# A change to a kernel

A Trainium2 kernel in raw Bass. Each change is traced through the code before it is run; then its result is given, and at the end why.

## The inputs

From the reference program:

~~~python
kernel_name = 'mk_adaln_ffn_d1_seqx_r8_f92179'
_drawn_inputs = setup_inputs
def setup_inputs(seed: int=0):
    np.random.seed(seed)
    _w = jnp.asarray
    def _rec_inputs():
        import jax
        import jax.numpy as jnp
        _rk = jax.random.key(seed)
        x = 7.22e-05 + 1 * jax.random.normal(jax.random.fold_in(_rk, 1), (16, 128, 256), jnp.float32)
        _lenS = 128 - jax.random.randint(jax.random.fold_in(_rk, 7), (16,), 0, max(1, 128 // 4) + 1, jnp.int32)
        _lenS2 = 128 - jax.random.randint(jax.random.fold_in(_rk, 8), (16,), 0, max(1, 128 // 4) + 1, jnp.int32)
        cond_2048 = jax.random.bernoulli(jax.random.fold_in(_rk, 11), 0.5063, (16, 256)).astype(jnp.float32)
        return (x, cond_2048)
    x, cond_2048 = _rec_inputs()
    def _L0_cond_setup():
        import jax, jax.numpy as jnp
        import numpy as np
        NH = 8
        NEG = -1e+30
        key = jax.random.key(seed)
        k1, k2, k3, k4 = jax.random.split(key, 4)
        B, D, T = (4, 128, 256)
        x = jax.random.normal(k1, (B, D, T), dtype=jnp.float32)
        mask = jax.random.randint(k2, (B, T), 0, 2).astype(jnp.float32)
        lim = float(np.sqrt(6.0 / (D + D)))
        Wq = jax.random.uniform(k3, (D, D), dtype=jnp.float32, minval=-lim, maxval=lim)
        Wo = jax.random.uniform(k4, (D, D), dtype=jnp.float32, minval=-lim, maxval=lim)
        return {'x': x, 'mask': mask, 'Wq': Wq, 'Wo': Wo}
    _L0_cond_all = _L0_cond_setup()
    _L0_cond_in = {k: v for k, v in _L0_cond_all.items() if k in ('Wq', 'Wo')}
    del _L0_cond_all
    def _L0_ffn_setup():
        import jax, jax.numpy as jnp
        import numpy as np
        B, S, H, I, E = (2, 256, 256, 176, 8)
        TOP_K = 2
        key = jax.random.key(seed)
        k0, k1, k2, k3, k4 = jax.random.split(key, 5)
        scale = float(np.sqrt(2.0 / (H + I)))
        return {'hidden_states': jax.random.normal(k0, (B, S, H), dtype=jnp.float32), 'router_w': jax.random.normal(k1, (E, H), dtype=jnp.float32) * H ** (-0.5), 'gate_w': jax.random.normal(k2, (E, I, H), dtype=jnp.float32) * scale, 'up_w': jax.random.normal(k3, (E, I, H), dtype=jnp.float32) * scale, 'down_w': jax.random.normal(k4, (E, H, I), dtype=jnp.float32) * scale}
    _L0_ffn_all = _L0_ffn_setup()
    _L0_ffn_in = {k: v for k, v in _L0_ffn_all.items() if k in ('router_w', 'gate_w', 'up_w', 'down_w')}
    del _L0_ffn_all
    return {'x': x, 'cond_2048': cond_2048, 'L0_cond_Wq': _L0_cond_in['Wq'], 'L0_cond_Wo': _L0_cond_in['Wo'], 'L0_ffn_router_w': _L0_ffn_in['router_w'], 'L0_ffn_gate_w': _L0_ffn_in['gate_w'], 'L0_ffn_up_w': _L0_ffn_in['up_w'], 'L0_ffn_down_w': _L0_ffn_in['down_w']}
def setup_inputs(seed=0):
    import zlib
    import numpy as np
    out = dict(_drawn_inputs(seed))
    spreads = {}
    factors = {}
    for name, (base, spread) in spreads.items():
        noise = np.random.default_rng([zlib.crc32(name.encode()), seed]).standard_normal(out[name].shape)
        drawn = base * np.exp(spread * noise) if base else spread * noise
        out[name] = jnp.asarray(drawn.astype(out[name].dtype))
    for name, factor in factors.items():
        out[name] = (out[name] * factor).astype(out[name].dtype)
    return out
~~~

## The kernel

This version passes the check below. Parts that the changes do not touch are left out, as marked.

~~~python
from contextlib import ExitStack
import numpy as np
import concourse.bass as bass
from concourse import mybir
F32 = mybir.dt.float32
BF16 = mybir.dt.bfloat16
I32 = mybir.dt.int32
U32 = mybir.dt.uint32
ALU = mybir.AluOpType
ACT = mybir.ActivationFunctionType
AX = mybir.AxisListType
P = 128
NEG = -1e30
NH = 8
DK = P // NH
RING = 3
SRING = 6
LEFT = [0, 1, 2, 0, 1, 0]
RIGHT = [0, 0, 0, 1, 1, 2]
LEFT_RUNS = [(0, 0, 3), (3, 0, 2), (5, 0, 1)]
RIGHT_RUNS = [(0, 0, -3), (3, 1, -2), (5, 2, 1)]
ROW_MASK = len(LEFT) * DK
ROW_MAX = ROW_MASK + 1
ROWS1 = ROW_MASK + 1
ROWS2 = ROW_MAX + 2
STACK_DMAS = len(LEFT_RUNS) + len(RIGHT_RUNS) + 1
def adaln_ffn(nc, x, cond, wqT, woT, routerT, guT, dnT, out):
    B, D, T = x.shape
    E = routerT.shape[1]
    I2 = guT.shape[2]
    I = I2 // 2
    IR = I - P
    NT = T // P
    VC = 2 * DK
    HG = P // VC
    TOK = B * D
    SLOT_TILES = TOK // P + E - 1
    NS = SLOT_TILES
    assert D == P and NT == 2 and B == 16
    ctx = ExitStack()
    with ctx:
        def sb(name, shape, dt=F32):
            return ctx.enter_context(nc.sbuf_tensor(name, shape, dt))
        def sem(name):
            return ctx.enter_context(nc.semaphore(name))
        def sems(name, n):
            return [sem(f"{name}{i}") for i in range(n)]
        bank = [ctx.enter_context(nc.psum_tensor(f"bank{i}", [P, 512], F32)) for i in range(8)]
        parts_dram = [nc.dram_tensor(f"parts_dram{r}", [2, 3, P, T], BF16, kind="Internal").ap() for r in range(RING)]
        mask_dram = nc.dram_tensor("mask_dram", [B, 2, NH, T], BF16, kind="Internal").ap()
        rows_dram = nc.dram_tensor("rows_dram", [TOK, 2 * T], F32, kind="Internal").ap()
        ident = sb("ident", [P, P])
        ident_b = sb("ident_b", [P, P], BF16)
        before = sb("before", [P, P], BF16)
        ones_b = sb("ones_b", [P, P], BF16)
        iota_p = sb("iota_p", [P, 1])
        iota_col = sb("iota_col", [P, P])
        iota_col_b = sb("iota_col_b", [P, P], BF16)
        iota_e = sb("iota_e", [P, B, E])
        iota_b = sb("iota_b", [P, B, NS], BF16)
        iota_s = sb("iota_s", [P, B, NS])
        fill = sb("fill", [P, E, B])
        tile_e = sb("tile_e", [1, NS, E])
        wq_sb = sb("wq_sb", [P, P])
        wo_sb = sb("wo_sb", [P, P])
        rt_sb = sb("rt_sb", [P, NT, E])
        gu_sb = sb("gu_sb", [P, NT, E, I2])
        dn_sb = sb("dn_sb", [P, E, T])
        dn2_sb = sb("dn2_sb", [IR, E, T])
        cond_sb = sb("cond_sb", [B, T])
        mask2 = sb("mask2", [B, 2, T], BF16)
        cond_all = sb("cond_all", [P, B, T])
        x_sb = sb("x_sb", [P, B, T])
        q_sb = sb("q_sb", [P, RING, T])
        rest = sb("rest", [P, T])
# ... lines 76 to 93 left out
        first = sb("first", [P, B])
# ... lines 95 to 124 left out
        gotT = sb("gotT", [P, 2, NT, P])
        silu = sb("silu", [P, 2, I])
        act_sb = sb("act_sb", [P, 2, I])
        actT = sb("actT", [P, 2, NT, P])
        y_sb = [sb(f"y_sb{r}", [P, T]) for r in range(SRING)]
        consts_made = sem("consts_made")
        iotas_made = sem("iotas_made")
        rows_made = sem("rows_made")
        cond_in = sem("cond_in")
        cond_all_in = sem("cond_all_in")
        weights_in = sem("weights_in")
        router_in = sem("router_in")
        experts_in = sem("experts_in")
        x_first_in = sem("x_first_in")
        x_rest_in = sem("x_rest_in")
        bias_made = sem("bias_made")
        mask_out = sem("mask_out")
        x_out = sem("x_out")
        q_done = sem("q_done")
        q_copied = sem("q_copied")
        parts_step = sem("parts_step")
        parts_made = sem("parts_made")
        parts_out = sems("parts_out", RING)
        stack_in = sems("stack_in", RING)
        vt_done = sem("vt_done")
        vt_copied = sem("vt_copied")
# ... lines 151 to 155 left out
        neg_copied = sem("neg_copied")
        max_in = sems("max_in", 2)
        s2_done = sem("s2_done")
        exp_done = sem("exp_done")
# ... lines 160 to 167 left out
        h_copied = sem("h_copied")
        h_out = sems("h_out", RING)
        hT_done = sem("hT_done")
        hT_copied = sem("hT_copied")
# ... lines 172 to 181 left out
        routed = sem("routed")
        got_in = sems("got_in", SRING)
        g_turned = sem("g_turned")
        g_copied = sem("g_copied")
# ... lines 186 to 191 left out
        y_done = sem("y_done")
        y_out = sems("y_out", SRING)
        class Step:
            def __init__(self, c, j, n, items, peeled):
                self.c, self.j, self.n, self.items, self.peeled = c, j, n, items, peeled
            def has(self, d):
                return not self.peeled or 0 <= self.c + d < self.items
            def first(self, d, k):
                return self.peeled and self.c + d < k
            def at(self, d, times=1, plus=0):
                if self.peeled:
                    return times * (self.c + d) + plus
                return self.j * (self.n * times) + (times * (self.c + d) + plus)
            def slot(self, d):
                return (self.c + d) % self.n
            def use(self, d, times=1, plus=0):
                k = times * ((self.c + d) // self.n) + plus
                return k if self.peeled else self.j * times + k
        def run_steps(eng, step, n, items, first, loops, last):
            for c in range(first):
                step(Step(c, 0, n, items, True))
            with eng.Fori(0, loops) as j:
                for u in range(n):
                    step(Step(first + u, j, n, items, False))
            for c in range(first + n * loops, last):
                step(Step(c, 0, n, items, True))
        def attention_steps(eng, step):
            run_steps(eng, step, RING, B, 2, 4, B + 2)
        def expert_steps(eng, step):
            run_steps(eng, step, SRING, NS, 4, 3, NS + 3)
        block = ctx.enter_context(nc.Block())
        @block.gpsimd
        def _(pool):
            g = nc.gpsimd
            n_waits = [0]
            def wait_step(semaphore, value):
                pool.wait_ge(semaphore, value)
                if not isinstance(value, int):
                    n_waits[0] += 1
                    g.tensor_tensor(idle[:, n_waits[0]:n_waits[0] + 1], one_e[0:1, 0:1], one_e[0:1, 0:1], ALU.add)
            g.memset(ident[:, :], 0.0).then_inc(consts_made, 1)
            g.memset(before[:, :], 1.0).then_inc(consts_made, 1)
            g.memset(ones_b[:, :], 1.0).then_inc(consts_made, 1)
            pool.wait_ge(consts_made, 3)
            g.affine_select(out=ident[:, :], in_=ident[:, :], compare_op=ALU.not_equal, fill=1.0, base=0,
                            pattern=[[-1, P]], channel_multiplier=1).then_inc(consts_made, 1)
            g.affine_select(out=before[:, :], in_=before[:, :], compare_op=ALU.is_gt, fill=0.0, base=0,
                            pattern=[[1, P]], channel_multiplier=-1).then_inc(consts_made, 1)
            pool.wait_ge(consts_made, 5)
            g.tensor_copy(ident_b[:, :], ident[:, :]).then_inc(consts_made, 1)
            g.memset(one_e[:, :], 1.0).then_inc(consts_made, 1)
            pool.wait_ge(consts_made, 7)
            pool.wait_ge(cond_all_in, 32)
            def make_parts(st, d):
                k, pt = st.slot(d), parts[:, st.slot(d)]
                wait_step(q_copied, st.at(d, 1, 1))
                if not st.first(d, RING):
                    wait_step(parts_out[k], st.use(d, 16))
                g.tensor_copy(pt[:, 0, 0, :], q_sb[:, k, :]).then_inc(parts_step, 1)
                wait_step(parts_step, st.at(d, 3, 1))
                g.tensor_tensor(rest[:, :], q_sb[:, k, :], pt[:, 0, 0, :], ALU.subtract).then_inc(parts_step, 1)
                wait_step(parts_step, st.at(d, 3, 2))
                g.tensor_copy(pt[:, 0, 1, :], rest[:, :]).then_inc(parts_step, 1)
                wait_step(parts_step, st.at(d, 3, 3))
                g.tensor_tensor(pt[:, 0, 2, :], rest[:, :], pt[:, 0, 1, :], ALU.subtract).then_inc(parts_made, 1)
                wait_step(parts_made, st.at(d, 4, 1))
                b = st.at(d)
                mask = cond_all[:, bass.ds(b, 1), :].rearrange("p o t -> p (o t)")
                for p in range(3):
                    g.tensor_tensor(pt[:, 1, p, :], pt[:, 0, p, :], mask, ALU.mult).then_inc(parts_made, 1)
            make_parts(Step(0, 0, RING, B, True), 0)
            make_parts(Step(1, 0, RING, B, True), 0)
            def step(st):
                if st.has(2):
                    make_parts(st, 2)
            attention_steps(pool, step)
            def iota(ap, pattern, base=0, per_partition=0):
                g.iota(ap, pattern, base=base, channel_multiplier=per_partition,
                       allow_small_or_imprecise_dtypes=True).then_inc(iotas_made, 1)
            iota(iota_p[:, :], [[0, 1]], 0, 1)
            iota(iota_col_b[:, :], [[1, P]])
            iota(iota_e[:, :, :], [[0, B], [1, E]], -E)
            iota(iota_b[:, :, :], [[1, B], [0, NS]])
            iota(iota_s[:, :, :], [[0, B], [1, NS]])
            iota(fill[:, :, :], [[0, E], [P, B]])
            iota(tile_e[:, :, :], [[1, NS], [0, E]])
            for k in range(RING):
                pool.wait_ge(h_out[k], 16 * len(range(k, B, RING)))
            pool.wait_ge(x_out, 16)
            pool.wait_ge(take_made, 1)
            out_rows = out.rearrange("b d t -> (b d) t")
            for n in range(NS + SRING):
                c, m = n % SRING, n - SRING
                if m >= 0:
                    pool.wait_ge(y_done, m + 1)
                    if m == 0:
                        pool.wait_ge(routed, 1)
                    g.indirect_dma_start(out_rows, bass.IndirectOffsetOnAxis(ap=put_i[:, m:m + 1], axis=0),
                                         y_sb[c][:, :], None, bounds_check=TOK - 1,
                                         oob_is_err=False).then_inc(y_out[c], 16)
                if n < NS:
                    g.indirect_dma_start(got[c][:, :], None, rows_dram[:, :],
                                         bass.IndirectOffsetOnAxis(ap=take_i[:, n:n + 1], axis=0)).then_inc(got_in[c], 16)
            for c in range(SRING):
                pool.wait_ge(y_out[c], 16 * len(range(c, NS, SRING)))
        @block.sync
        def _(sp):
            sp.dma_start(wq_sb[:, :], wqT).then_inc(weights_in, 16)
            sp.dma_start(x_sb[:, 0:2, :], x[0:2].rearrange("b d t -> d b t")).then_inc(x_first_in, 16)
            sp.dma_start(cond_sb[:, :], cond).then_inc(cond_in, 16)
            def load_cond(a, b):
                sp.dma_start(cond_all[:, a:b, :].rearrange("p b t -> p (b t)"),
                             cond[a:b, :].rearrange("(o b) t -> o (b t)", o=1).to_broadcast([P, (b - a) * T])).then_inc(cond_all_in, 16)
            load_cond(0, 2)
            sp.wait_ge(bias_made, 2)
            for side in range(2):
                sp.dma_start(mask_dram[:, side, :, :],
                             mask2[:, side:side + 1, :].to_broadcast([B, NH, T])).then_inc(mask_out, 16)
            load_cond(2, B)
            sp.dma_start(x_sb[:, 2:4, :], x[2:4].rearrange("b d t -> d b t")).then_inc(x_rest_in, 16)
            sp.dma_start(x_sb[:, 4:B, :], x[4:B].rearrange("b d t -> d b t")).then_inc(x_rest_in, 16)
            sp.dma_start(wo_sb[:, :], woT).then_inc(weights_in, 16)
            sp.dma_start(rt_sb[:, :, :], routerT.rearrange("(k p) e -> p k e", p=P)).then_inc(router_in, 16)
            def ready(st, *values):
                return values if st.peeled else [sp.snap(a) for a in values]
            def write_parts(st, d):
                k = st.slot(d)
                sp.wait_ge(parts_made, st.at(d, 4, 4))
                sp.dma_start(parts_dram[k].rearrange("s p r t -> r (s p) t"),
                             parts[:, k, :, :, :].rearrange("r s p t -> r (s p) t")).then_inc(parts_out[k], 16)
            def read_stack(st, d):
                k = st.slot(d)
                b, = ready(st, st.at(d))
                if not st.first(d, RING):
                    sp.wait_ge(s2_done, st.at(d - RING, NH, NH))
                sp.dma_start(stack[k][ROW_MASK:ROW_MASK + 1, :, :, :],
                             mask_dram[bass.ds(b, 1), :, :, :]).then_inc(stack_in[k], 16)
                sp.wait_ge(parts_out[k], st.use(d, 16, 16))
                for side, runs in enumerate((LEFT_RUNS, RIGHT_RUNS)):
                    for row, p, n in runs:
                        src = parts_dram[k][side, p:p + max(n, 1)].rearrange("p (k h) t -> p k (h t)", h=NH)
                        if n > 0:
                            src = src.rearrange("p k w -> (p k) w")
                        else:
                            src = src.to_broadcast([-n, DK, NH * T])
                        sp.dma_start(stack[k][row * DK:(row + abs(n)) * DK, side, :, :].rearrange("r h t -> r (h t)"),
                                     src).then_inc(stack_in[k], 16)
            def write_max(st, d, half):
                sp.wait_ge(neg_copied, st.at(d, 2, half + 1))
                n = NH // 2
                sp.dma_start(stack[st.slot(d)][ROW_MAX:ROW_MAX + 2, 1, half * n:half * n + n, :],
                             neg_rows[:, half, :]).then_inc(max_in[half], 16)
            write_parts(Step(0, 0, RING, B, True), 0)
            sp.wait_ge(mask_out, 32)
            sp.wait_ge(rows_made, RING)
            read_stack(Step(0, 0, RING, B, True), 0)
            write_parts(Step(1, 0, RING, B, True), 0)
            for k in range(NT):
                sp.dma_start(gu_sb[:, k, :, :], guT[:, k * P:(k + 1) * P, :].rearrange("e p i -> p e i")).then_inc(experts_in, 16)
            sp.dma_start(dn_sb[:, :, :], dnT[:, 0:P, :].rearrange("e i t -> i e t")).then_inc(experts_in, 16)
            sp.dma_start(dn2_sb[:, :, :], dnT[:, P:I, :].rearrange("e i t -> i e t")).then_inc(experts_in, 16)
            sp.dma_start(rows_dram[:, T:2 * T], x.rearrange("b d t -> (b d) t")).then_inc(x_out, 16)
            def step(st):
                if st.has(1):
                    read_stack(st, 1)
                if st.has(-1):
                    write_max(st, -1, 1)
                if st.has(2):
                    write_parts(st, 2)
                if st.has(-2):
                    t, copied = ready(st, st.at(-2, P), st.at(-2, 1, 1))
                    sp.wait_ge(h_copied, copied)
                    sp.dma_start(rows_dram[bass.ds(t, P), 0:T], h_sb[:, st.slot(-2), :]).then_inc(h_out[st.slot(-2)], 16)
                if st.has(0):
                    write_max(st, 0, 0)
            attention_steps(sp, step)
        @block.tensor
        def _(pe):
            t_ = nc.tensor
            def project_q(st, d):
                if st.first(d, 3):
                    pe.wait_ge(*((x_first_in, 16) if st.first(d, 2) else (x_rest_in, 32)))
                b = st.at(d)
                if not st.first(d, 1):
                    pe.wait_ge(q_copied, st.at(d))
                t_.matmul(bank[5][:, 0:T], wq_sb[:, :], x_sb[:, bass.ds(b, 1), :].rearrange("p o t -> p (o t)"), start=True, stop=True).then_inc(q_done, 1)
            def turn_values(st, d):
                pe.wait_ge(q_copied, st.at(d, 1, 1))
                if not st.first(d, 2):
                    pe.wait_ge(neg_copied, st.at(d - 2, 2, 2))
                elif not st.first(d, 1):
                    pe.wait_ge(vt_copied, 1)
                for k in range(NT):
                    mm = t_.transpose(bank[6][:, k * P:(k + 1) * P], q_sb[:, st.slot(d), k * P:(k + 1) * P], ident[:, :])
                mm.then_inc(vt_done, 1)
            def turn_max(st, d, half):
                pe.wait_ge(neg_made, st.at(d, 2, half + 1))
                last = d + (2 if half == 1 else 1)
                last = min(st.c + last, B) if st.peeled else st.at(last)
                pe.wait_ge(vt_copied, last if half == 1 else (min(st.c + d + 2, B) if st.peeled else st.at(d, 1, 2)))
                if half == 0 and not st.first(d, 1):
                    pe.wait_ge(neg_copied, st.at(d, 2))
                to = bank[6][:, :].bitcast(BF16)
                for q in range(NT):
                    mm = t_.transpose(to[0:NH, q * P:(q + 1) * P],
                                      neg_max[:, half, q, :, :].rearrange("p a h -> p (a h)"), ident_b[:, :])
                mm.then_inc(neg_turned, 1)
            def scores_for_max(st, h):
                k = st.slot(0)
                if h == 0:
                    pe.wait_ge(stack_in[k], st.use(0, 16 * STACK_DMAS, 16 * STACK_DMAS))
                if h >= 2 or not st.first(0, 1):
                    pe.wait_ge(max_done, st.at(0, NH, h - 1))
                for q in range(NT):
                    mm = t_.matmul(bank[h % 2][:, q * T:(q + 1) * T], stack[k][0:ROWS1, 1, h, q * P:(q + 1) * P],
                                   stack[k][0:ROWS1, 0, h, :], start=True, stop=True)
                mm.then_inc(s1_done, 1)
            def scores_for_exp(st, h):
                k = st.slot(-1)
                if h % 4 == 0:
                    pe.wait_ge(max_in[h // 4], st.at(-1, 16, 16))
                if h >= 2 or not st.first(-1, 1):
                    pe.wait_ge(exp_done, st.at(-1, NH, h - 1))
                for q in range(NT):
                    mm = t_.matmul(bank[2 + h % 2][:, q * T:(q + 1) * T], stack[k][0:ROWS2, 0, h, q * P:(q + 1) * P],
                                   stack[k][0:ROWS2, 1, h, :], start=True, stop=True)
                mm.then_inc(s2_done, 1)
            def apply_probs(st, d, g):
                pe.wait_ge(exp_done, st.at(d, NH, HG * (g + 1)))
                if g == 0:
                    if not st.first(d, 1):
                        pe.wait_ge(pv_copied, st.at(d))
                    pe.wait_ge(vt_copied, st.at(d, 1, 1))
                for k in range(NT):
                    for c in range(HG):
                        mm = t_.matmul(bank[4][c * VC:(c + 1) * VC, g * T:(g + 1) * T], v_sb[:, st.slot(d), k, HG * g + c, :],
                                       probs[:, HG * g + c, k, :], start=(k == 0), stop=(k == NT - 1))
                mm.then_inc(pv_done, 1)
            def turn_products(st):
                pe.wait_ge(pv_copied, st.at(-2, 1, 1))
                if not st.first(-2, 1):
                    pe.wait_ge(lg_copied, st.at(-2))
                for q in range(NT):
                    for g in range(NH // HG):
                        mm = t_.transpose(bank[7][:, (q * NT + g) * P:(q * NT + g + 1) * P],
                                          pv_sb[:, g, q * P:(q + 1) * P], ident[:, :])
                mm.then_inc(pvT_done, 1)
            def turn_context(st):
                pe.wait_ge(norm_done, st.at(-2, 1, 1))
                for k in range(NT):
                    mm = t_.transpose(bank[7][:, k * P:(k + 1) * P], ctx_sb[:, k, :], ident[:, :])
                mm.then_inc(ctxT_done, 1)
            def project_out(st):
                pe.wait_ge(ctxT_copied, st.at(-2, 1, 1))
                t_.matmul(bank[7][:, 0:T], wo_sb[:, :], ctxT[:, :], start=True, stop=True).then_inc(h_done, 1)
            def turn_hidden(st):
                pe.wait_ge(h_copied, st.at(-2, 1, 1))
                for k in range(NT):
                    mm = t_.transpose(bank[7][:, k * P:(k + 1) * P], h_sb[:, st.slot(-2), k * P:(k + 1) * P], ident[:, :])
                mm.then_inc(hT_done, 1)
            def router(st):
                pe.wait_ge(hT_copied, st.at(-2, 1, 1))
                for k in range(NT):
                    mm = t_.matmul(bank[7][:, 0:E], hT[:, k, :], rt_sb[:, k, :], start=(k == 0), stop=(k == NT - 1))
                mm.then_inc(lg_done, 1)
            pe.wait_ge(weights_in, 32)
            pe.wait_ge(router_in, 16)
            pe.wait_ge(consts_made, 7)
            s0 = Step(0, 0, RING, B, True)
            project_q(s0, 0)
            project_q(s0, 1)
            turn_values(s0, 0)
            def step(st):
                for h in range(NH):
                    if st.has(0):
                        scores_for_max(st, h)
                    if st.has(-1):
                        scores_for_exp(st, h)
                    if h == 0 and st.has(-1):
                        turn_max(st, -1, 1)
                    if h == 0 and st.has(-2):
                        apply_probs(st, -2, 1)
                    if h == 1 and st.has(2):
                        project_q(st, 2)
                    if h == 2 and st.has(-2):
                        turn_products(st)
                    if h == 3 and st.has(1):
                        turn_values(st, 1)
                    if h == 4 and st.has(-2):
                        turn_context(st)
                    if h == 5 and st.has(-2):
                        project_out(st)
                    if h == 5 and st.has(-1):
                        apply_probs(st, -1, 0)
                    if h == 6 and st.has(-2):
                        turn_hidden(st)
                    if h == 6 and st.has(0):
                        turn_max(st, 0, 0)
                    if h == 7 and st.has(-2):
                        router(st)
            attention_steps(pe, step)
            pe.wait_ge(onehot_made, 1)
            hot = onehot_b[:, :, :].rearrange("p b e -> p (b e)")
            t_.matmul(bank[0][:, 0:B * E], before[:, :], hot, start=True, stop=False)
            for d in range(1, B):
                mm = t_.matmul(bank[0][:, d * E:B * E], ones_b[:, :], hot[:, 0:(B - d) * E], start=False, stop=(d == B - 1))
            for b in range(B):
                mm = t_.matmul(bank[1][:, 0:E], ones_b[:, :], onehot_b[:, b, :], start=(b == 0), stop=(b == B - 1))
            mm.then_inc(ranks_done, 1)
            pe.wait_ge(cols_made, 1)
# ... lines 502 to 505 left out
            pe.wait_ge(routed, 1)
            pe.wait_ge(experts_in, 64)
            def expert_of(st, d):
                m = st.at(d)
                return pe.value_load(expert_i[0:1, bass.ds(m, 1)], min_val=0, max_val=E - 1)
            def slot_step(st):
                if st.has(0):
                    c = st.slot(0)
                    pe.wait_ge(got_in[c], st.use(0, 16, 16))
                    if not st.first(0, 1):
                        pe.wait_ge(g_copied, st.at(0))
                    for k in range(NT):
                        mm = t_.transpose(bank[0][:, k * P:(k + 1) * P], got[c][:, k * P:(k + 1) * P], ident[:, :])
                    mm.then_inc(g_turned, 1)
                if st.has(-1):
                    m2 = (st.c - 1) % 2
                    e = expert_of(st, -1)
                    pe.wait_ge(g_copied, st.at(-1, 1, 1))
                    if not st.first(-1, 2):
                        pe.wait_ge(act_done, st.at(-1, 1, -1))
                    for k in range(NT):
                        mm = t_.matmul(bank[1 + m2][:, 0:I2], gotT[:, m2, k, :],
                                       gu_sb[:, k, bass.ds(e, 1), :].rearrange("p a i -> p (a i)"),
                                       start=(k == 0), stop=(k == NT - 1))
                    mm.then_inc(gu_done, 1)
                if st.has(-2):
                    m2 = (st.c - 2) % 2
                    pe.wait_ge(act_done, st.at(-2, 1, 1))
                    if not st.first(-2, 1):
                        pe.wait_ge(a_copied, st.at(-2))
                    t_.transpose(bank[3][:, 0:P], act_sb[:, m2, 0:P], ident[:, :])
                    t_.transpose(bank[3][0:IR, P:2 * P], act_sb[:, m2, P:I], ident[:, :]).then_inc(a_turned, 1)
                if st.has(-3):
                    m2 = (st.c - 3) % 2
                    e = expert_of(st, -3)
                    pe.wait_ge(a_copied, st.at(-3, 1, 1))
                    if not st.first(-3, 2):
                        pe.wait_ge(y_done, st.at(-3, 1, -1))
                    t_.matmul(bank[4 + m2][:, 0:T], actT[:, m2, 0, :],
# ... lines 545 to 550 left out
        def _(act):
            a = nc.scalar
            def copy_q(st, d):
                pe_b = bank[5][:, 0:T]
                act.wait_ge(q_done, st.at(d, 1, 1))
                if not st.first(d, RING):
                    act.wait_ge(parts_made, st.at(d - RING, 4, 4))
                    act.wait_ge(vt_done, st.at(d - RING, 1, 1))
                a.copy(q_sb[:, st.slot(d), :], pe_b).then_inc(q_copied, 1)
            def exponential(st, h):
                act.wait_ge(s2_done, st.at(-1, NH, h + 1))
                if h % HG == 0 and not st.first(-1, 1):
                    act.wait_ge(pv_done, st.at(-1, 2, h // HG - 1))
                a.activation(probs[:, h, :, :].rearrange("p k t -> p (k t)"), bank[2 + h % 2][:, 0:NT * T], ACT.Exp,
                             scale=float(DK) ** -0.5).then_inc(exp_done, 1)
            s0 = Step(0, 0, RING, B, True)
            copy_q(s0, 0)
            copy_q(s0, 1)
            def step(st):
                for h in range(NH):
                    if st.has(-1):
                        exponential(st, h)
                    if h == 1 and st.has(-2):
                        act.wait_ge(pv_done, st.at(-2, 2, 2))
                        if not st.first(-2, 1):
                            act.wait_ge(pvT_done, st.at(-2))
                        a.copy(pv_sb[:, :, :].rearrange("p g t -> p (g t)"), bank[4][:, :]).then_inc(pv_copied, 1)
                    if h == 2 and st.has(2):
                        copy_q(st, 2)
                    if h == 4 and st.has(-2):
                        act.wait_ge(ctxT_done, st.at(-2, 1, 1))
                        a.copy(ctxT[:, :], bank[7][:, 0:T]).then_inc(ctxT_copied, 1)
                    if h == 5 and st.has(-2):
                        act.wait_ge(h_done, st.at(-2, 1, 1))
                        if not st.first(-2, RING):
                            act.wait_ge(h_out[st.slot(-2)], st.use(-2, 16))
                        a.copy(h_sb[:, st.slot(-2), :], bank[7][:, 0:T]).then_inc(h_copied, 1)
                    if h == 6 and st.has(-2):
                        act.wait_ge(hT_done, st.at(-2, 1, 1))
                        a.copy(hT[:, :, :].rearrange("p k d -> p (k d)"), bank[7][:, 0:T]).then_inc(hT_copied, 1)
                    if h == 7 and st.has(-2):
                        act.wait_ge(lg_done, st.at(-2, 1, 1))
                        b = st.at(-2)
                        a.copy(logits[:, bass.ds(b, 1), :].rearrange("p a e -> p (a e)"), bank[7][:, 0:E]).then_inc(lg_copied, 1)
            attention_steps(act, step)
            act.wait_ge(gap_made, 1)
# ... lines 597 to 618 left out
        def _(dve):
# ... lines 620 to 630 left out
            def copy_values(st, d):
                dve.wait_ge(vt_done, st.at(d, 1, 1))
                v.tensor_copy(v_sb[:, st.slot(d), :, :, 0:DK],
                              bank[6][:, 0:T].rearrange("p (k c h) -> p k h c", k=NT, h=NH)).then_inc(vt_copied, 1)
            def copy_max(st, d, half):
                dve.wait_ge(neg_turned, st.at(d, 2, half + 1))
                if not st.first(d, 1):
                    dve.wait_ge(max_in[half], st.at(d, 16))
                v.tensor_copy(neg_rows[:, half, :], bank[6][:, :].bitcast(BF16)[0:NH, 0:T]).then_inc(neg_copied, 1)
            def negate_max(st, half):
                dve.wait_ge(max_done, st.at(0, NH, 4 * half + 4))
                v.tensor_scalar(neg_max[:, half, :, 0, :], row_max[:, half, :, :], -1.0, None, ALU.mult).then_inc(neg_hi_made, 1)
                dve.wait_ge(neg_hi_made, st.at(0, 2, half + 1))
                v.scalar_tensor_tensor(out=neg_max[:, half, :, 1, :], in0=row_max[:, half, :, :], scalar=-1.0,
                                       in1=neg_max[:, half, :, 0, :], op0=ALU.mult, op1=ALU.subtract).then_inc(neg_made, 1)
            copy_values(Step(0, 0, RING, B, True), 0)
            def normalize(st):
                dve.wait_ge(pvT_done, st.at(-2, 1, 1))
                pv = bank[7][:, :].rearrange("p (g c) -> p g c", c=VC)
                v.reciprocal(rsum[:, :], pv[:, :, DK]).then_inc(recip_done, 1)
                dve.wait_ge(recip_done, st.at(-2, 1, 1))
                v.tensor_tensor(ctx_sb[:, :, :].rearrange("p k (h c) -> p (k h) c", h=NH), pv[:, :, 0:DK],
                                rsum[:, :].rearrange("p (g o) -> p g o", o=1).to_broadcast([P, NT * NH, DK]),
                                ALU.mult).then_inc(norm_done, 1)
            def step(st):
                for h in range(NH):
                    if st.has(0):
                        dve.wait_ge(s1_done, st.at(0, NH, h + 1))
                        v.tensor_reduce(row_max[:, h // 4, :, h % 4:h % 4 + 1],
                                        bank[h % 2][:, 0:NT * T].rearrange("p (q k) -> p q k", q=NT), AX.X, ALU.max).then_inc(max_done, 1)
                    if h == 0 and st.has(-1):
                        copy_max(st, -1, 1)
                    if h == 3 and st.has(-2):
                        normalize(st)
                    if h == 4 and st.has(1):
                        copy_values(st, 1)
                    if h == 3 and st.has(0):
                        negate_max(st, 0)
                    if h == 6 and st.has(0):
                        copy_max(st, 0, 0)
                if st.has(0):
                    negate_max(st, 1)
            attention_steps(dve, step)
            steps = [0]
            def then(ins):
                steps[0] += 1
                ins.then_inc(route_step, 1)
                dve.wait_ge(route_step, steps[0])
            dve.wait_ge(lg_copied, B)
            dve.wait_ge(iotas_made, 7)
            for b in range(B):
                last = v.max(out=top[:, b, :], in_=logits[:, b, :])
            then(last)
            v.tensor_tensor(gap[:, :], top[:, :, 1], top[:, :, 0], ALU.subtract).then_inc(gap_made, 1)
            best = top[:, :, 0:1].to_broadcast([P, B, E])
            then(v.tensor_tensor(picked[:, :, :], logits[:, :, :], best, ALU.is_equal))
            then(v.tensor_tensor(picked[:, :, :], picked[:, :, :], iota_e[:, :, :], ALU.mult))
            then(v.tensor_reduce(first[:, :], picked[:, :, :], AX.X, ALU.min))
            first_b = first[:, :].rearrange("p (b o) -> p b o", o=1).to_broadcast([P, B, E])
            then(v.tensor_tensor(onehot[:, :, :], iota_e[:, :, :], first_b, ALU.is_equal))
            v.tensor_copy(onehot_b[:, :, :], onehot[:, :, :]).then_inc(onehot_made, 1)
            dve.wait_ge(gap_exp, 1)
            then(v.tensor_scalar(gate[:, :], gate[:, :], 1.0, None, ALU.add))
            then(v.reciprocal(gate[:, :], gate[:, :]))
            then(v.tensor_copy(w_part[:, 0, :], gate[:, :]))
# ... lines 696 to 699 left out
            then(v.tensor_copy(count[:, :], bank[1][:, 0:E]))
            then(v.tensor_tensor(filled[:, :, :], count[:, :].rearrange("p (e o) -> p e o", o=1).to_broadcast([P, E, B]),
                                 fill[:, :, :], ALU.is_gt))
            then(v.tensor_reduce(tiles[:, :], filled[:, :, :], AX.X, ALU.add))
            then(v.tensor_tensor_scan(tiles_to[:, :], one_e[:, :], tiles[:, :], 0.0, ALU.mult, ALU.add))
            then(v.tensor_tensor(start[:, :], tiles_to[:, :], tiles[:, :], ALU.subtract))
            start_b = start[:, :].rearrange("p (o e) -> p o e", o=1).to_broadcast([P, B, E])
            then(v.scalar_tensor_tensor(out=place[:, :, :], in0=start_b, scalar=float(P),
                                        in1=bank[0][:, 0:B * E].rearrange("p (b e) -> p b e", b=B), op0=ALU.mult, op1=ALU.add))
            then(v.tensor_tensor(place[:, :, :], place[:, :, :], onehot[:, :, :], ALU.mult))
            then(v.tensor_reduce(pos[:, :], place[:, :, :], AX.X, ALU.add))
            then(v.tensor_copy(pos_i[:, :], pos[:, :]))
            then(v.tensor_scalar(hi_i[:, :], pos_i[:, :], 7, None, ALU.logical_shift_right))
            then(v.tensor_scalar(lo_i[:, :], pos_i[:, :], P - 1, None, ALU.bitwise_and))
            then(v.tensor_copy(hi[:, :], hi_i[:, :]))
            then(v.tensor_copy(lo[:, :], lo_i[:, :]))
            for b in range(B):
                v.tensor_scalar(lo_hot[:, b, :], iota_col_b[:, :], lo[:, b:b + 1], None, ALU.is_equal)
            def per_token(ap):
                return ap.rearrange("p (b o) -> p b o", o=1).to_broadcast([P, B, NS])
            then(v.tensor_tensor(cols[:, :, 0, :], iota_s[:, :, :], per_token(hi[:, :]), ALU.is_equal))
            v.tensor_tensor(cols[:, :, 1, :], cols[:, :, 0, :], iota_b[:, :, :], ALU.mult)
            v.tensor_scalar(cols[:, :, 2, :], cols[:, :, 0, :], iota_p[:, 0:1], None, ALU.mult)
            for p in range(3):
                last = v.tensor_tensor(cols[:, :, 3 + p, :], cols[:, :, 0, :], per_token(w_part[:, p, :]), ALU.mult)
            last.then_inc(cols_made, 1)
            to_b = tiles_to[0:1, :].rearrange("p (o e) -> p o e", o=1).to_broadcast([1, NS, E])
            then(v.tensor_tensor(expert_cmp[:, :, :], tile_e[:, :, :], to_b, ALU.is_ge))
# ... lines 728 to 755 left out
def kernel(x, cond_2048, L0_cond_Wq, L0_cond_Wo, L0_ffn_router_w, L0_ffn_gate_w, L0_ffn_up_w, L0_ffn_down_w):
# ... lines 757 to 761 left out
    wqT = np.asarray(L0_cond_Wq).reshape(NH, dk, -1).transpose(2, 1, 0).reshape(-1, NH * dk)
# ... lines 763 to 769 left out
    for name, a in data.items():
        a = np.ascontiguousarray(a)
        arrays[f"in_{name}"] = a
        args.append(nc.dram_tensor(f"in_{name}", a.shape, mb.dt.from_np(a.dtype), kind="ExternalInput").ap())
    args.append(nc.dram_tensor("out_0", x.shape, mb.dt.from_np(x.dtype), kind="ExternalOutput").ap())
# ... lines 775 to 778 left out
~~~

## The check

Each version is built for the chip and then run in the instruction-level simulator with its race detector on. The run must end, and the outputs must be finite and agree with the reference within bounds. A version can fail by a data race, a semaphore race, a deadlock, NaN or inf, wrong values, a read of memory that it has not written, or a refusal by the build. The simulator fills memory that was never written with NaN and refuses most reads of bytes that still belong to an earlier tile.

## Change 1, to the kernel above

~~~diff
--- before.py
+++ after.py
@@ -54,7 +54,6 @@
         before = sb("before", [P, P], BF16)
         ones_b = sb("ones_b", [P, P], BF16)
         iota_p = sb("iota_p", [P, 1])
-        iota_col = sb("iota_col", [P, P])
         iota_col_b = sb("iota_col_b", [P, P], BF16)
         iota_e = sb("iota_e", [P, B, E])
         iota_b = sb("iota_b", [P, B, NS], BF16)
@@ -132,7 +131,8 @@
         rows_made = sem("rows_made")
         cond_in = sem("cond_in")
         cond_all_in = sem("cond_all_in")
-        weights_in = sem("weights_in")
+        wq_in = sem("wq_in")
+        wo_in = sem("wo_in")
         router_in = sem("router_in")
         experts_in = sem("experts_in")
         x_first_in = sem("x_first_in")
@@ -241,9 +241,11 @@
             g.tensor_copy(ident_b[:, :], ident[:, :]).then_inc(consts_made, 1)
             g.memset(one_e[:, :], 1.0).then_inc(consts_made, 1)
             pool.wait_ge(consts_made, 7)
-            pool.wait_ge(cond_all_in, 32)
+            pool.wait_ge(cond_all_in, 16)
             def make_parts(st, d):
                 k, pt = st.slot(d), parts[:, st.slot(d)]
+                if st.first(d, 5) and not st.first(d, 2):
+                    pool.wait_ge(cond_all_in, 48 if not st.first(d, 4) else 32)
                 wait_step(q_copied, st.at(d, 1, 1))
                 if not st.first(d, RING):
                     wait_step(parts_out[k], st.use(d, 16))
@@ -277,7 +279,7 @@
             iota(tile_e[:, :, :], [[1, NS], [0, E]])
             for k in range(RING):
                 pool.wait_ge(h_out[k], 16 * len(range(k, B, RING)))
-            pool.wait_ge(x_out, 16)
+            pool.wait_ge(x_out, 16 * B)
             pool.wait_ge(take_made, 1)
             out_rows = out.rearrange("b d t -> (b d) t")
             for n in range(NS + SRING):
@@ -296,7 +298,7 @@
                 pool.wait_ge(y_out[c], 16 * len(range(c, NS, SRING)))
         @block.sync
         def _(sp):
-            sp.dma_start(wq_sb[:, :], wqT).then_inc(weights_in, 16)
+            sp.dma_start(wq_sb[:, :], wqT).then_inc(wq_in, 16)
             sp.dma_start(x_sb[:, 0:2, :], x[0:2].rearrange("b d t -> d b t")).then_inc(x_first_in, 16)
             sp.dma_start(cond_sb[:, :], cond).then_inc(cond_in, 16)
             def load_cond(a, b):
@@ -307,11 +309,8 @@
             for side in range(2):
                 sp.dma_start(mask_dram[:, side, :, :],
                              mask2[:, side:side + 1, :].to_broadcast([B, NH, T])).then_inc(mask_out, 16)
-            load_cond(2, B)
+            load_cond(2, 4)
             sp.dma_start(x_sb[:, 2:4, :], x[2:4].rearrange("b d t -> d b t")).then_inc(x_rest_in, 16)
-            sp.dma_start(x_sb[:, 4:B, :], x[4:B].rearrange("b d t -> d b t")).then_inc(x_rest_in, 16)
-            sp.dma_start(wo_sb[:, :], woT).then_inc(weights_in, 16)
-            sp.dma_start(rt_sb[:, :, :], routerT.rearrange("(k p) e -> p k e", p=P)).then_inc(router_in, 16)
             def ready(st, *values):
                 return values if st.peeled else [sp.snap(a) for a in values]
             def write_parts(st, d):
@@ -346,31 +345,39 @@
             sp.wait_ge(rows_made, RING)
             read_stack(Step(0, 0, RING, B, True), 0)
             write_parts(Step(1, 0, RING, B, True), 0)
-            for k in range(NT):
-                sp.dma_start(gu_sb[:, k, :, :], guT[:, k * P:(k + 1) * P, :].rearrange("e p i -> p e i")).then_inc(experts_in, 16)
-            sp.dma_start(dn_sb[:, :, :], dnT[:, 0:P, :].rearrange("e i t -> i e t")).then_inc(experts_in, 16)
-            sp.dma_start(dn2_sb[:, :, :], dnT[:, P:I, :].rearrange("e i t -> i e t")).then_inc(experts_in, 16)
-            sp.dma_start(rows_dram[:, T:2 * T], x.rearrange("b d t -> (b d) t")).then_inc(x_out, 16)
+            sp.dma_start(wo_sb[:, :], woT).then_inc(wo_in, 16)
+            sp.dma_start(rt_sb[:, :, :], routerT.rearrange("(k p) e -> p k e", p=P)).then_inc(router_in, 16)
             def step(st):
+                if st.has(1) and not st.first(1, 2):
+                    write_parts(st, 1)
+                if st.has(-1):
+                    write_max(st, -1, 1)
                 if st.has(1):
                     read_stack(st, 1)
-                if st.has(-1):
-                    write_max(st, -1, 1)
-                if st.has(2):
-                    write_parts(st, 2)
+                if st.has(0):
+                    write_max(st, 0, 0)
                 if st.has(-2):
-                    t, copied = ready(st, st.at(-2, P), st.at(-2, 1, 1))
+                    t, b, copied = ready(st, st.at(-2, P), st.at(-2), st.at(-2, 1, 1))
                     sp.wait_ge(h_copied, copied)
                     sp.dma_start(rows_dram[bass.ds(t, P), 0:T], h_sb[:, st.slot(-2), :]).then_inc(h_out[st.slot(-2)], 16)
-                if st.has(0):
-                    write_max(st, 0, 0)
+                    sp.dma_start(rows_dram[bass.ds(t, P), T:2 * T],
+                                 x_sb[:, bass.ds(b, 1), :].rearrange("p a t -> p (a t)")).then_inc(x_out, 16)
+                if st.peeled and st.c == 0:
+                    load_cond(4, B)
+                    sp.dma_start(x_sb[:, 4:B, :], x[4:B].rearrange("b d t -> d b t")).then_inc(x_rest_in, 16)
+                if st.peeled and st.c in (14, 15):
+                    k = st.c - 14
+                    sp.dma_start(gu_sb[:, k, :, :], guT[:, k * P:(k + 1) * P, :].rearrange("e p i -> p e i")).then_inc(experts_in, 16)
+                if st.peeled and st.c == 16:
+                    sp.dma_start(dn_sb[:, :, :], dnT[:, 0:P, :].rearrange("e i t -> i e t")).then_inc(experts_in, 16)
+                    sp.dma_start(dn2_sb[:, :, :], dnT[:, P:I, :].rearrange("e i t -> i e t")).then_inc(experts_in, 16)
             attention_steps(sp, step)
         @block.tensor
         def _(pe):
             t_ = nc.tensor
             def project_q(st, d):
-                if st.first(d, 3):
-                    pe.wait_ge(*((x_first_in, 16) if st.first(d, 2) else (x_rest_in, 32)))
+                if st.first(d, 5):
+                    pe.wait_ge(*((x_first_in, 16) if st.first(d, 2) else (x_rest_in, 16 if st.first(d, 4) else 32)))
                 b = st.at(d)
                 if not st.first(d, 1):
                     pe.wait_ge(q_copied, st.at(d))
@@ -443,6 +450,8 @@
                 mm.then_inc(ctxT_done, 1)
             def project_out(st):
                 pe.wait_ge(ctxT_copied, st.at(-2, 1, 1))
+                if st.first(-2, 1):
+                    pe.wait_ge(wo_in, 16)
                 t_.matmul(bank[7][:, 0:T], wo_sb[:, :], ctxT[:, :], start=True, stop=True).then_inc(h_done, 1)
             def turn_hidden(st):
                 pe.wait_ge(h_copied, st.at(-2, 1, 1))
@@ -451,11 +460,12 @@
                 mm.then_inc(hT_done, 1)
             def router(st):
                 pe.wait_ge(hT_copied, st.at(-2, 1, 1))
+                if st.first(-2, 1):
+                    pe.wait_ge(router_in, 16)
                 for k in range(NT):
                     mm = t_.matmul(bank[7][:, 0:E], hT[:, k, :], rt_sb[:, k, :], start=(k == 0), stop=(k == NT - 1))
                 mm.then_inc(lg_done, 1)
-            pe.wait_ge(weights_in, 32)
-            pe.wait_ge(router_in, 16)
+            pe.wait_ge(wq_in, 16)
             pe.wait_ge(consts_made, 7)
             s0 = Step(0, 0, RING, B, True)
             project_q(s0, 0)
@@ -479,14 +489,14 @@
                         turn_values(st, 1)
                     if h == 4 and st.has(-2):
                         turn_context(st)
+                    if h == 5 and st.has(0):
+                        turn_max(st, 0, 0)
                     if h == 5 and st.has(-2):
                         project_out(st)
                     if h == 5 and st.has(-1):
                         apply_probs(st, -1, 0)
                     if h == 6 and st.has(-2):
                         turn_hidden(st)
-                    if h == 6 and st.has(0):
-                        turn_max(st, 0, 0)
                     if h == 7 and st.has(-2):
                         router(st)
             attention_steps(pe, step)
@@ -666,7 +676,7 @@
                         copy_values(st, 1)
                     if h == 3 and st.has(0):
                         negate_max(st, 0)
-                    if h == 6 and st.has(0):
+                    if h == 5 and st.has(0):
                         copy_max(st, 0, 0)
                 if st.has(0):
                     negate_max(st, 1)
~~~

### Trace

1. The hunks in order.
 - `iota_col` (128 x 128 F32) is removed.
 - `weights_in` becomes `wq_in` and `wo_in`.
 - Pool waits for `cond_all_in` 16, then 32 or 48 inside `make_parts`. Its final `x_out` wait becomes 16·16 = 256.
 - SP: `wq_sb` raises `wq_in`, `load_cond(2, B)` becomes `load_cond(2, 4)`, and the loads of x 4:B, `wo_sb` and `rt_sb` leave the head. `wo_sb` and `rt_sb` follow `write_parts` of item 1. The expert loads and the bulk `rows_dram` copy go.
 - The SP step is reordered. It gains a per-item store from `x_sb` into the right half of `rows_dram`, the loads of items 4:B at c = 0, and the expert loads at c = 14, 15, 16.
 - PE: `project_q` splits its `x_rest_in` wait into 16 and 32. `wo_in` and `router_in` are awaited inside `project_out` and `router` under `st.first(-2, 1)`.
 - `turn_max(0, 0)` and `copy_max(0, 0)` move from h = 6 to h = 5.

2. Names. No printed line reads `iota_col`; `lo_hot` uses `iota_col_b`. Printed uses of `weights_in` are all replaced. The left-out lines are partly unseen, so a use there cannot be excluded. Space shrinks.

3. The earlier `turn_max`: could it wait for something behind it? At c = 0, DVE runs `negate_max(st, 0)` at h = 3 and `copy_values(st, 1)` at h = 4. PE issues `turn_values(st, 1)` at h = 3, so `vt_copied` reaches 2 before h = 5 needs it. At h = 5 DVE reduces head 5 first, and PE issued `scores_for_max(st, 5)` before `turn_max`. In bank 6, `vt_copied` orders the earlier transposes' reader and `neg_copied` guards the next `turn_values`. The move is ordered.

4. SP order: is there a cycle?
 - c = 0: `read_stack(1)` needs parts 1, already written out. `write_max(0, 0)` needs `neg_copied` 1, supplied by PE and DVE in their own step 0.
 - c = 1: `write_parts(2)` needs `parts_made` 12, from Pool's step 0. `write_max(-1, 1)` needs `neg_copied` 2, from PE h = 0 of step 1. `read_stack(2)` uses a fresh slot.
 - c = 2: `write_parts(3)` needs 16, from Pool's step 1. `write_max(1, 1)` precedes `read_stack(3)`, which waits for `s2_done` 8 from PE's step 1. Then `write_max(2, 0)` and `h_copied` 1 both come from PE's step 2 without a later SP item.
 
 A middle trip repeats c = 2 with shifted values, and c = 15 to 17 drop parts through `has`. No cycle appears.

5. Per-item stores: items 0 to 15 give 16 stores of 16, so 256 is exact. The halves `0:T` and `T:2*T` are disjoint. The expert loads still total 4·16 = 64.

6. The `x_rest_in` split: can the 16 wait be met by the second load? At c = 0, PE's `project_q(st, 2)` at h = 1 waits for 16 before issuing `turn_max` at h = 5. That leads to `neg_copied` 1, SP's `write_max(st, 0, 0)`, and only then the 4:B load. The wait is thus past before the second DMA exists, so this closes.

7. `cond_all_in`: is the same chain present? `load_cond(0, 2)` and `load_cond(2, 4)` have between them only SP's wait on `bias_made` and two mask stores. No printed line makes SP wait for Pool's `pool.wait_ge(cond_all_in, 16)`; the producer of `bias_made` is left out. The Trainium skill (DMA: Bandwidth & Descriptors) states that DMA completion is not FIFO per issuing engine, and that two in-flight DMAs sharing one semaphore can fill each other's count. The 16 wait is therefore ambiguous on the printed lines. The 32 wait has the same weakness against `load_cond(4, B)`: SP's step 0 never waits for parts 2. This is a possible semaphore race.

8. Now the guard `first`: `return self.peeled and self.c + d < k`. It is false in every rolled step. `attention_steps` passes first = 2, loops = 4, so only c = 0, 1 and c = 14 to 17 are peeled; c = 2 to 13 are in `Fori`. Which trip carries item 4?
 - `project_q(st, 2)`: item 2 at c = 0 and item 3 at c = 1 both satisfy `first(d, 4)`, so they wait for 16. Item 4 comes at c = 2, unpeeled, so `st.first(d, 5)` is False and no wait is emitted. At c = 14 item 16 does not exist. The value 32 is never awaited on PE in any trip.
 - `make_parts(st, 2)`: item 4 is likewise at c = 2, so the value 48 is never awaited.
 - `project_out`: item 0 is processed at c = 2, unpeeled; `st.first(-2, 1)` is False. At c = 14, c − 2 = 12. `wo_in` is never awaited.
 - `router`: the same for `router_in`.

9. Does something else order those bytes? SP issues the x 4:B DMA at the end of its step 0 and never waits for `x_rest_in`. PE's item 4 matmul waits only for `q_copied` 4, which comes from items 0 to 3. Issue may be ordered through `neg_copied` and later SP increments, but the completion of the load is reported only on `x_rest_in`, last read at 16. The DMA page says only the full completion count shows that data landed. So the write of `x_sb[:, 4:B, :]` and the read of `x_sb[:, 4]` are unordered. The same holds for `cond_all[:, 4]` read by Pool, `wo_sb` read at PE h = 5 of c = 2, and `rt_sb` at h = 7. The SP per-item store reads `x_sb` with the same missing edge from item 4 on.

10. Would the values survive? The loads have one or two attention steps to land, so NaN or stale data need not show. The removed head waits (`weights_in` 32, `router_in` 16, `x_rest_in` 32, `cond_all_in` 32) were the only printed coverage, and nothing replaces them on the rolled path.

11. Weighing. Steps 8 and 9 give four missing orderings, present on every schedule: the guards meant to carry the waits can never be true at c = 2. Step 7 gives a shared-count ambiguity that is met earlier in time, but depends on how overlapping DMAs on one queue are counted. Deadlock and build refusal found no support. The forecast is a data race, with the unawaited loads of `x_sb` 4:B, `cond_all` 4:B, `wo_sb` and `rt_sb` as its places; the semaphore race on `cond_all_in` is the close second.

Verdict before the run: it fails with a data race (chance of passing: 4 in 100).

### Result

The version failed with a semaphore race.

~~~text
SemaphoreRace: SP (I-431) increments semaphore 104:cond_all_in from 16 to 32 and is not ordered after Pool (I-65)'s wait for it >= 16, which can be met by SP (I-427) (incremented it to 16) and also by this update: on hardware the wait may pass after either.
~~~

## Trying a fix

Step 7 found it: `load_cond(2, 4)` (SP I-431, 16 to 32) can meet Pool I-65's wait for 16 meant for `load_cond(0, 2)` (I-427). The middle load needs its own semaphore. Steps 8 and 9 name four waits still missing; they move ahead of the rolled loop.

~~~diff
--- before.py
+++ after.py
@@ -132,4 +132,5 @@
         cond_in = sem("cond_in")
         cond_all_in = sem("cond_all_in")
+        cond_mid_in = sem("cond_mid_in")
         wq_in = sem("wq_in")
         wo_in = sem("wo_in")
@@ -245,6 +246,6 @@
             def make_parts(st, d):
                 k, pt = st.slot(d), parts[:, st.slot(d)]
-                if st.first(d, 5) and not st.first(d, 2):
-                    pool.wait_ge(cond_all_in, 48 if not st.first(d, 4) else 32)
+                if st.first(d, 4) and not st.first(d, 2):
+                    pool.wait_ge(cond_mid_in, 16)
                 wait_step(q_copied, st.at(d, 1, 1))
                 if not st.first(d, RING):
@@ -267,4 +268,6 @@
                 if st.has(2):
                     make_parts(st, 2)
+                if st.peeled and st.c == 1:
+                    pool.wait_ge(cond_all_in, 32)
             attention_steps(pool, step)
             def iota(ap, pattern, base=0, per_partition=0):
@@ -302,7 +305,7 @@
             sp.dma_start(x_sb[:, 0:2, :], x[0:2].rearrange("b d t -> d b t")).then_inc(x_first_in, 16)
             sp.dma_start(cond_sb[:, :], cond).then_inc(cond_in, 16)
-            def load_cond(a, b):
+            def load_cond(a, b, done=cond_all_in):
                 sp.dma_start(cond_all[:, a:b, :].rearrange("p b t -> p (b t)"),
-                             cond[a:b, :].rearrange("(o b) t -> o (b t)", o=1).to_broadcast([P, (b - a) * T])).then_inc(cond_all_in, 16)
+                             cond[a:b, :].rearrange("(o b) t -> o (b t)", o=1).to_broadcast([P, (b - a) * T])).then_inc(done, 16)
             load_cond(0, 2)
             sp.wait_ge(bias_made, 2)
@@ -310,5 +313,5 @@
                 sp.dma_start(mask_dram[:, side, :, :],
                              mask2[:, side:side + 1, :].to_broadcast([B, NH, T])).then_inc(mask_out, 16)
-            load_cond(2, 4)
+            load_cond(2, 4, cond_mid_in)
             sp.dma_start(x_sb[:, 2:4, :], x[2:4].rearrange("b d t -> d b t")).then_inc(x_rest_in, 16)
             def ready(st, *values):
@@ -377,6 +380,6 @@
             t_ = nc.tensor
             def project_q(st, d):
-                if st.first(d, 5):
-                    pe.wait_ge(*((x_first_in, 16) if st.first(d, 2) else (x_rest_in, 16 if st.first(d, 4) else 32)))
+                if st.first(d, 4):
+                    pe.wait_ge(*((x_first_in, 16) if st.first(d, 2) else (x_rest_in, 16)))
                 b = st.at(d)
                 if not st.first(d, 1):
@@ -451,6 +454,4 @@
             def project_out(st):
                 pe.wait_ge(ctxT_copied, st.at(-2, 1, 1))
-                if st.first(-2, 1):
-                    pe.wait_ge(wo_in, 16)
                 t_.matmul(bank[7][:, 0:T], wo_sb[:, :], ctxT[:, :], start=True, stop=True).then_inc(h_done, 1)
             def turn_hidden(st):
@@ -461,6 +462,4 @@
             def router(st):
                 pe.wait_ge(hT_copied, st.at(-2, 1, 1))
-                if st.first(-2, 1):
-                    pe.wait_ge(router_in, 16)
                 for k in range(NT):
                     mm = t_.matmul(bank[7][:, 0:E], hT[:, k, :], rt_sb[:, k, :], start=(k == 0), stop=(k == NT - 1))
@@ -500,4 +499,8 @@
                     if h == 7 and st.has(-2):
                         router(st)
+                if st.peeled and st.c == 1:
+                    pe.wait_ge(x_rest_in, 32)
+                    pe.wait_ge(wo_in, 16)
+                    pe.wait_ge(router_in, 16)
             attention_steps(pe, step)
             pe.wait_ge(onehot_made, 1)
~~~

`load_cond(4, B)` may stay on `cond_all_in`: SP issues it after parts of item 0, hence after Pool's wait for 16. The waits at c = 1 precede every rolled read, and SP issues the awaited loads by the end of its step 0, so no cycle is visible. One semaphore is added. Remaining risk lies in the second 16 wait on `x_rest_in`, whose later increment follows the counted one, and in left-out lines. Chance of passing: 85 in 100.

The patched version passed the check.

The run confirms that separating the middle load cures the semaphore race; the patched version was not run on a chip. The four waits at c = 1 were not tested apart from that cure, and likely add more order than needed. With them, `wo_in` and `router_in` are awaited before step 2, ahead of the reads at h = 5 and h = 7.

## Why change 1 failed

When several DMAs raise one semaphore, a wait for a partial sum is safe only if each uncounted increment is ordered after the wait or after the counted increments. Before the change two loads shared the semaphore too, but Pool waited for 32, their full sum.

A chip could be harmed (not run): by the Trainium skill's DMA page, engines finish independently, so a later load may fill the count while `cond_all` still holds stale partitions for Pool's multiply.

The trace in hindsight. Step 7 reached the cause; step 11 went wrong by ranking it below data races that it called present on every schedule.

Steps 9 and 10 treated a load as unordered because no wait on its own semaphore runs. Step 8's guard arithmetic is right, but step 9 overlooked that the DMA page makes the increment a strongly ordered write, landing after every earlier write from that SDMA engine. SP issues `read_stack` of item 2 after the loads of `wo_sb`, `rt_sb` and items 4:B. PE waits for that `stack_in` in full at c = 2, h = 0, before the reads; Pool follows through `q_copied`. If one stack DMA there uses all 16 engines, as its 48-row run suggests, the reads are likely covered. The patched version's waits at c = 1 state that order directly instead of leaving it to the stack DMAs.

Step 6 treats the wait at c = 0 alone. `project_q` of item 3 waits for 16 again at c = 1, when the 4:B load may already be issued; that is safe because the load's increment follows the counted one.

Step 7's remark that the 32 wait has the same weakness against `load_cond(4, B)` is likely false. SP issues the load of x 2:4 after `load_cond(0, 2)` and `load_cond(2, 4)`, and PE waits for it in full at c = 0, before `neg_copied` 1 lets SP issue `load_cond(4, B)`. All three earlier loads span 128 partitions and so likely use all 16 engines; the strongly ordered increments of the x load then follow the counted ones, and the increment of `load_cond(4, B)` comes after them.

To carry over. When several DMAs raise one semaphore, check for each partial-count wait that every increment it does not count is ordered after the wait or after the increments it counts; a wait for the full sum needs no such order, and neither does one semaphore per load.
